# A change to a kernel

A Trainium2 kernel in raw Bass. Each change is traced through the code before it is run; then its result is given, and at the end why.

## The inputs

From the reference program:

~~~python
kernel_name = 'mk_gps_d2_gnn_r8_4cd360'
~~~

The reference program's inputs, by name, type and shape:

~~~text
x: float32 [1250, 512]
src: int32 [41250]
dst: int32 [41250]
L0_gnn_W_self: float32 [512, 512]
L0_gnn_W_neigh: float32 [512, 512]
L0_gnn_bias: float32 [512]
L0_gnn_gamma: float32 [512]
L0_gnn_beta: float32 [512]
L0_mix_Wq: float32 [512, 512]
L0_mix_bq: float32 [512]
L0_mix_Wk: float32 [512, 512]
L0_mix_bk: float32 [512]
L0_mix_Wv: float32 [512, 512]
L0_mix_bv: float32 [512]
L0_ffn_w_gate: float32 [1408, 512]
L0_ffn_w_up: float32 [1408, 512]
L0_ffn_w_down: float32 [512, 1408]
L1_gnn_W_l: float32 [512, 512]
L1_gnn_b_l: float32 [512]
L1_gnn_W_r: float32 [512, 512]
L1_gnn_gamma: float32 [512]
L1_gnn_beta: float32 [512]
L1_mix_w_qkv: float32 [512, 1536]
L1_mix_proj_mat: float32 [8, 64, 64]
L1_mix_w_proj: float32 [512, 512]
L1_mix_b_proj: float32 [512]
L1_ffn_w_gating: float32 [512, 16]
L1_ffn_w1: float32 [16, 512, 256]
L1_ffn_w2: float32 [16, 256, 512]
~~~

## The kernel

This version passes the check below. Parts that the changes do not touch are left out, as marked.

~~~python
from contextlib import ExitStack, contextmanager
import concourse.bass as bass
from concourse import mybir
F32, F16, I32 = mybir.dt.float32, mybir.dt.float16, mybir.dt.int32
ALU, ACT, AX = mybir.AluOpType, mybir.ActivationFunctionType, mybir.AxisListType
ds = bass.ds
N, D, E = 1250, 512, 41250
TP, NT = 125, 10
KT = D // 128
CHUNKS = [(0, 418), (418, 416), (834, 416)]
H, DH = 8, 64
FFN, FT = 1408, 11
NE, HID, CAP = 16, 256, 312
CT = CAP // 3
SLOTS = NE * CAP
A_SCALE, W_SCALE = 16.0, 64.0
UNSCALE = 1.0 / (A_SCALE * W_SCALE)
EPS = 1e-5
PASSES = [(0, 0), (0, 1), (1, 0)]
# ... lines 20 to 30 stand in the diff
        self.eng, self.sem, self.base, self.k = eng, sem, 0, 0
    def mark(self, ins):
        ins.then_inc(self.sem, 1)
        self.k += 1
        return self.base + self.k
    def after(self, mark):
        self.eng.wait_ge(self.sem, mark)
    def step(self, ins):
        self.after(self.mark(ins))
    @contextmanager
    def loop(self, count, marks):
        base = self.base + self.k
        with self.eng.Fori(0, count) as i:
            self.base, self.k = i * marks + base, 0
            yield i
            assert self.k == marks, (self.k, marks)
        self.base, self.k = base + count * marks, 0
class Banks:
    def __init__(self, full, free):
        self.full, self.free, self.before, self.uses, self.count = full, free, {}, {}, [0] * 8
    def stage(self, name, uses):
        self.before[name], self.uses[name] = list(self.count), uses
        for b, n in uses.items():
            self.count[b] += n
    def acquire(self, eng, stage, b, k):
        eng.wait_ge(self.free[b], k + (self.before[stage][b] + 1))
    def filled(self, eng, stage, b, k):
        eng.wait_ge(self.full[b], k + (self.before[stage][b] + 1))
    def emptied(self, eng, stage, b, k):
        eng.wait_ge(self.free[b], k + (self.before[stage][b] + 2))
    def after_products(self, eng, stage):
        for b, n in self.uses[stage].items():
            eng.wait_ge(self.full[b], self.before[stage][b] + n)
    def after_evacuation(self, eng, stage):
        for b, n in self.uses[stage].items():
            eng.wait_ge(self.free[b], self.before[stage][b] + n + 1)
def gps_two_layers(nc, t, out):
    ctx = ExitStack()
    with ctx:
# ... lines 70 to 77 left out
        def at(name, shape, dt, where, offset=0):
            return nc.alloc_sbuf_tensor_at(name, shape, dt, offset=start[where] + offset)
# ... lines 80 to 82 left out
        X = at("X", [TP, NT, D], F32, "X")
        XN = at("XN", [TP, NT, D], F32, "XN")
        XK = at("XK", [TP, 2, NT, D], F16, "XK")
        XT = at("XT", [128, 2, KT, N], F16, "XT")
        MT = at("MT", [128, 2, KT, N], F16, "MT")
        AT = at("AT", [TP, 2, NT, N], F16, "AT")
        W = [at(f"W{s}", [128, 2, 2048], F16, "W", 8192 * s) for s in range(3)]
        STG = [at(f"STG{s}", [128, 2048], F32, "STG", 8192 * s) for s in range(2)]
        def rows(s):
            return W[s][:, :, :].rearrange("p a (k o) -> p a k o", k=KT)
# ... lines 93 to 119 stand in the diff
        GU = at("GU", [128, 2, 2, 2, KT * 128], F16, "BC")
# ... lines 121 to 123 left out
        G = at("G", [128, KT, N], F32, "AT")
# ... lines 125 to 133 left out
        ZB = at("ZB", [128, KT, 2], F32, "BC", 4096)
        IDNS = at("IDNS", [128, 128], F32, "BC", 4128)
        WG = at("WG", [128, KT * NE], F32, "BC", 4640)
        WGS = at("WGS", [128, 2, KT, NE], F16, "BC", 4896)
# ... lines 138 to 144 stand in the diff
        HH = at("HH", [128, 2, 2, 2, CAP], F16, "AT", 4992)
# ... lines 146 to 148 left out
        CARRY = at("CARRY", [TP, NT + 1, 2 * NE], F32, "AT", 38144)
# ... lines 150 to 155 left out
        slots_in = nc.dram_tensor("slots_in", [SLOTS + 2 * N, D], F32).ap()
# ... lines 157 to 167 left out
        IDN = small("IDN", [128, 128], F32)
        ONES = small("ONES", [128, 128], F32)
        ONES16 = small("ONES16", [128, 128], F16)
        TRI16 = small("TRI16", [128, 128], F16)
        IOTA_S = small("IOTA_S", [128, ONE_COL], F16)
        IOTA_D = small("IOTA_D", [128, 128], F16)
# ... lines 174 to 177 left out
        SM8 = small("SM8", [TP, 2, 3, H], F32)
        COL = small("COL", [128, 8, KT], F32)
        KSUM3 = small("KSUM3", [128, KT, 3], F32)
        KMX = small("KMX", [128, 3], F32)
        BK, BL, G1, B1, KMAX, KBIAS, KSUM, KREC = (COL[:, n, :] for n in range(8))
# ... lines 183 to 187 left out
        LOHI = small("LOHI", [128, 2, NT], F32)
        LOHIR = small("LOHIR", [128, 2, NT], F32)
        PLAN = small("PLAN", [1, 3, NT + 1], F32)
        MULT = small("MULT", [1, 32], F32)
        PLANI = small("PLANI", [1, 3, NT + 1], I32)
        EPSC = small("EPSC", [128, 1], F32)
        EPSW = small("EPSW", [128, 1], F32)
        PS = ctx.enter_context(nc.psum_tensor("PS", [128, 8, 512], F32))
        B = [PS[:, b, :] for b in range(8)]
        def sem(name):
            return ctx.enter_context(nc.semaphore(name))
        bank_full = [sem(f"bank{b}_full") for b in range(8)]
# ... lines 200 to 209 stand in the diff
            ("gnn1", {b: 2 for b in range(6)}), ("qk1", {b: 4 for b in range(6)}), ("v1", {6: 5, 7: 5}),
# ... lines 211 to 220 left out
        staged = [sem(f"staged{s}") for s in range(2)]
        high_split = sem("high_split")
        weight_ready = sem("weight_ready")
        stored = sem("stored")
        dve_own, act_own, pool_own = sem("dve_own"), sem("act_own"), sem("pool_own")
        std_ready, xn_ready, xk_high, xk_low, xt_high = (
# ... lines 227 to 249 stand in the diff
            return 16 * sum(stage_slot(m) == stage_slot(n) for m in range(min(n, NU) + 1)) if n < NU else None
        def plan(eng, T):
            lo = eng.value_load(PLANI[0:1, 0, T:T + 1], min_val=0, max_val=ER)
            n = eng.value_load(PLANI[0:1, 1, T:T + 1], min_val=1, max_val=(ER + SEG) // SEG + 1)
            before = eng.value_load(PLANI[0:1, 2, T:T + 1], min_val=0, max_val=NT * ((ER + SEG) // SEG + 1))
            return lo, n, before
# ... lines 256 to 264 left out
        zero_made, zero_stored, scattered, slots_high, relu_made, relu_high, relu_low = (
            sem(n) for n in ("zero_made", "zero_stored", "scattered", "slots_high", "relu_made", "relu_high", "relu_low"))
# ... lines 267 to 279 left out
        def _(sp):
# ... lines 281 to 307 stand in the diff
                if n == 2:
                    bk.after_evacuation(sp, "counts_T")
                    sp.dma_start(counts_low_kept, AT[:, 1, :, :]).then_inc(counts_spilled, 16)
                if n < 2:
                    sp.wait_ge(weight_ready, 4 + n)
                else:
                    sp.wait_ge(ternary, n - 1)
                st = STG[(n + 1) % 2]
                for a in range(2):
# ... lines 317 to 322 stand in the diff
            bk.after_products(sp, "ffn")
            sp.wait_ge(ffn_low, FT)
            sp.dma_start(AT[:, 1, :, :], counts_low_kept).then_inc(counts_back, 16)
            sp.dma_start(WG[:, :].rearrange("p (k e) -> p k e", k=KT), t["L1_ffn_w_gating"].rearrange("(k p) e -> p k e", p=128)).then_inc(route_loaded, 16)
# ... lines 327 to 359 left out
            for i in range(NT):
                sp.wait_ge(y_ready, i + 1)
                sp.dma_start(out[i * TP:(i + 1) * TP, :], X[:, i, :]).then_inc(stored, 16)
            sp.wait_ge(stored, 16 * NT)
        @block.gpsimd
        def _(pool):
# ... lines 366 to 372 stand in the diff
            g.memset(ONES[:, :], 1.0).then_inc(consts_made, 1)
# ... lines 374 to 397 left out
            def keep_low(done):
                with pool.Fori(0, NT) as i:
                    pool.wait_ge(xk_high, i + (done + 1))
                    g.tensor_tensor(XK[:, 1, ds(i, 1), :], XN[:, ds(i, 1), :], XK[:, 0, ds(i, 1), :], ALU.subtract).then_inc(xk_low, 1)
# ... lines 402 to 415 stand in the diff
                _, n, before = plan(pool, T)
                acc = ACCI[T % 2]
                if T >= 2:
# ... lines 419 to 425 stand in the diff
                ones = acc[:, :, ONE_COL:ONE_COL + 1]
# ... lines 427 to 432 stand in the diff
                 .then_inc(quantised, 1)
# ... lines 434 to 490 left out
        def _(act):
            s = nc.scalar
            own = Own(act, act_own)
            def split_high(n):
                act.wait_ge(prescaled, n + 1)
                if n in last_use:
                    bk.after_products(act, last_use[n])
                s.activation(W[unit_slot[n]][:, 0, :], STG[stage_slot(n)][:, :], ACT.Copy).then_inc(high_split, 1)
            def norm_parts(stage, banks, done, std_done, keep):
# ... lines 500 to 503 left out
                with act.Fori(0, NT // 2) as i:
                    for u in range(2):
                        if keep:
                            act.wait_ge(xn_ready, i * 2 + (done + u + 1))
                            s.activation(XK[:, 0, ds(i * 2 + u, 1), :], XN[:, ds(i * 2 + u, 1), :], ACT.Copy).then_inc(xk_high, 1)
                        bk.filled(act, stage, banks[u], i)
                        s.activation(XT[:, 0, :, ds(i * (2 * TP) + u * TP, TP)],
                                     B[banks[u]][:, 0:KT * TP].rearrange("p (k n) -> p k n", k=KT), ACT.Copy).then_inc(xt_high, 1)
# ... lines 512 to 558 stand in the diff
                    for u in range(2):
# ... lines 560 to 688 left out
        def _(pe):
# ... lines 690 to 693 left out
            def sum_products(dst, pairs):
                for n, (a, b) in enumerate(pairs):
                    last = te.matmul(dst, a, b, start=(n == 0), stop=(n == len(pairs) - 1))
                return last
# ... lines 698 to 705 left out
            def by_token(stage, banks, terms, weights_done=0):
                with pe.Fori(0, NT // 2) as i:
                    for u in range(2):
                        bk.acquire(pe, stage, banks[u], i)
                        sum_products(B[banks[u]][:TP, :], [
                            (a[:, pa, k, ds(i * (2 * TP) + u * TP, TP)], w[:, pw, k, :])
                            for a, w, kt in terms for k in range(kt) for pa, pw in PASSES
                        ]).then_inc(bank_full[banks[u]], 1)
            def by_feature(stage, banks, m, terms, use):
                for c, (lo, n) in enumerate(CHUNKS):
                    bk.acquire(pe, stage, banks[c], use)
                    sum_products(B[banks[c]][:, 0:n], [
                        (w[:, pw, k, m * 128:(m + 1) * 128], a[:, pa, k, lo:lo + n])
                        for a, w in terms for k in range(KT) for pw, pa in PASSES
                    ]).then_inc(bank_full[banks[c]], 1)
# ... lines 721 to 775 stand in the diff
                    bk.acquire(pe, "counts_T", b, T)
                    for j in range(min(4, NT - 4 * b)):
                        sb = 4 * b + j
                        last = te.transpose(B[b][:TP, j * TP:(j + 1) * TP], ACC[T % 2][:, sb // 5, sb % 5 * TP:(sb % 5 + 1) * TP],
                                            IDN[:TP, :TP])
# ... lines 781 to 797 stand in the diff
                    counts_transposes(T - 1)
# ... lines 799 to 968 left out
        def _(dve):
            v = nc.vector
            own = Own(dve, dve_own)
            def heads(x):
                return x.rearrange("p (h d) -> p h d", h=H)
            def norm(stage, banks, n, keep_low_waits=None):
# ... lines 975 to 993 left out
                with dve.Fori(0, NT // 2) as i:
                    for u in range(2):
                        dve.wait_ge(xt_high, i * 2 + (NT * (n + (n == 3)) + u + 1))
# ... lines 997 to 1063 stand in the diff
            def per_tile(x):
                return x.unsqueeze(1).to_broadcast([128, NT, 3])
            own.mark(v.scalar_tensor_tensor(RANGE[:, 0, 0, :, :], per_tile(RED[:, 0, :]), 0.5, thr, ALU.add, ALU.is_gt))
            own.step(v.scalar_tensor_tensor(RANGE[:, 0, 1, :, :], per_tile(RED[:, 1, :]), TP - 0.5, thr, ALU.subtract, ALU.is_lt))
            own.step(v.tensor_tensor(RANGE[:, 0, 2, :, :], RANGE[:, 0, 0, :, :], RANGE[:, 0, 1, :, :], ALU.mult))
            for a in range(2):
# ... lines 1070 to 1088 stand in the diff
            own.step(v.tensor_scalar(PLAN[0:1, 0, 0:NT], LOHI[0:1, 0, :], float(ER), None, ALU.min))
# ... lines 1090 to 1095 left out
            for T in range(NT):
# ... lines 1097 to 1103 stand in the diff
                both = I2[:, ds((f + 1) % 2, 1), :, :].rearrange("p a h c -> p (a h c)")
                v.tensor_scalar(LH[:, 0, :], both, int(BASE) - 1, None, ALU.bitwise_and).then_inc(dve_free, 1)
                v.tensor_scalar(LH[:, 1, :], both, 12, None, ALU.logical_shift_right).then_inc(lohi_ready, 1)
# ... lines 1107 to 1113 left out
            for T in range(NT):
                lo, n, before = plan(dve, T)
                own.step(v.tensor_scalar(DREL[:, T % 2, :], DST[:, :], -float(TP * T), None, ALU.add))
# ... lines 1117 to 1128 stand in the diff
            unpack(before + n)
# ... lines 1130 to 1431 left out
~~~

## The check

Each version is built for the chip and then run in the instruction-level simulator with its race detector on. The run must end, and the outputs must be finite and agree with the reference within bounds. A version can fail by a data race, a semaphore race, a deadlock, NaN or inf, wrong values, a read of memory that it has not written, or a refusal by the build. The simulator fills memory that was never written with NaN and refuses most reads of bytes that still belong to an earlier tile.

## Change 1, to the kernel above

~~~diff
--- before.py
+++ after.py
@@ -20,11 +20,13 @@
 EC, ER = 128, E // 128
 NCH = 384
 SEG = 12
-RING = 4
+RING = 6
+SHARE = 4
 BASE = 4096.0
 HS = N // 2
 HW = 314
 ONE_COL = 626
+PER_SEG = 1 + SEG - SEG // SHARE
 FAR = 2048.0
 class Own:
     def __init__(self, eng, sem):
@@ -93,27 +95,29 @@
         BC = at("BC", [TP, 6, D], F32, "BC")
         BQ, BV, BIAS, GAMMA, BETA, BPROJ = (BC[:, n, :] for n in range(6))
         QT = at("QT", [128, KT, N], F32, "XN")
-        V = at("V", [TP, NT, D], F32, "MT")
-        EKT = at("EKT", [128, KT, N], F32, "AT")
-        EK = at("EK", [TP, NT, D], F32, "AT", 20000)
-        QW = at("QW", [TP, 2, D], F32, "AT", 40512)
-        CTX = at("CTX", [128, KT, 128], F32, "AT", 44608)
-        IDX = at("IDX", [128, 2, 3, EC], I32, "AT", 46656)
+        EK = at("EK", [TP, NT, D], F32, "AT")
+        V = at("V", [TP, NT, KT, 130], F32, "AT", 20480)
+        QW = at("QW", [TP, 2, 2, D], F32, "AT", 20480)
+        CTX = at("CTX", [128, KT, 128], F32, "AT", 41280)
+        KTOP = at("KTOP", [TP, D], F32, "AT", 43328)
+        KDIAG = at("KDIAG", [128, KT, 128], F32, "AT", 45376)
+        IDX = at("IDX", [128, 2, 3, EC], I32, "MT", 17408)
         IDXF = at("IDXF", [128, 2, 3, EC], F32, "MT")
-        SRC, SRCV, DST = (at(n, [128, NCH], F32, "MT", 3072 + 1536 * k) for k, n in enumerate(("SRC", "SRCV", "DST")))
-        DREL = at("DREL", [128, 2, NCH], F32, "MT", 7680)
-        I2 = at("I2", [TP, 2, 2, HW], I32, "MT", 10752)
-        TMP = at("TMP", [128, 3, EC], F32, "MT", 15776 + 32)
+        SRC, SRCV, DST, SRCB = (at(n, [128, NCH], F32, "MT", 5024 + 1536 * k) for k, n in enumerate(("SRC", "SRCV", "DST", "SRCB")))
+        DREL = at("DREL", [128, 2, NCH], F16, "MT", 11168)
+        I2 = at("I2", [TP, 2, 2, HW], I32, "MT")
+        TMP = at("TMP", [128, 3, EC], F32, "MT", 12704)
+        ONEHOT_D = at("ONEHOT_D", [128, 2, SEG, 128], F16, "MT", 14240)
         ONEHOT_S = at("ONEHOT_S", [128, RING, 2 * HW], F16, "XN")
-        ONEHOT_D = at("ONEHOT_D", [128, RING, 128], F16, "XN", 5056)
-        ACC = [at(f"ACC{n}", [TP, 2, 2 * HW], F32, "XN", 6080 + 5024 * n) for n in range(2)]
-        ACCI = [at(f"ACCI{n}", [TP, 2, 2 * HW], I32, "XN", 6080 + 5024 * n) for n in range(2)]
-        RANGE = at("RANGE", [128, 2, 3, NT, 3], F32, "XN", 16128)
+        AWAY = at("AWAY", [128, ONE_COL], F32, "XN", 7552)
+        ACC = [at(f"ACC{n}", [TP, 2, 2 * HW], F32, "XN", 10080 + 5024 * n) for n in range(2)]
+        ACCI = [at(f"ACCI{n}", [TP, 2, 2 * HW], I32, "XN", 10080 + 5024 * n) for n in range(2)]
+        RANGE = at("RANGE", [128, 2, 3, NT, 3], F32, "AT", 47424)
         LH = at("LH", [TP, 2, 2 * HW], I32, "W", 16384)
         DG = at("DG", [128, N], F32, "XN")
         DIAG = at("DIAG", [TP, NT, TP], F32, "XN", 5024)
         MTMP = at("MTMP", [128, 2, 3, 418], F32, "XN", 10048)
-        STEPS = at("STEPS", [1, NT, 32], F32, "XN", 17504)
+        STEPS = at("STEPS", [1, NT, 32], F32, "AT", 48160)
         HT = at("HT", [128, 2, FT, N], F16, "XN")
         GATED = at("GATED", [128, 3, 418], F32, "XN", 55008)
         WD = at("WD", [128, 2, FT, D], F16, "W")
@@ -138,7 +142,7 @@
         GSTATS = at("GSTATS", [128, KT, 3, 6], F32, "BC", 5152)
         GMV = at("GMV", [128, KT, 2], F32, "BC", 5440)
         GCOL = at("GCOL", [128, 4, KT], F32, "BC", 5472)
-        ZERO = at("ZERO", [128, 512], F32, "MT")
+        ZERO = at("ZERO", [128, 512], F32, "STG", 1536 * 4)
         XET = at("XET", [128, 2, 2, KT, CAP], F16, "XK")
         XE = at("XE", [CT, 2, 3, D], F32, "MT")
         HTMP = at("HTMP", [128, 2, 2 * CAP], F32, "AT")
@@ -200,10 +204,9 @@
         bank_free = [sem(f"bank{b}_free") for b in range(8)]
         bk = Banks(bank_full, bank_free)
         stages = [
-            ("ln0_T", {0: 5, 1: 5}), ("mix_q", {2: 5, 3: 5}), ("mix_qT", {4: 5, 5: 5}),
-            ("mix_k", {0: 2, 1: 2, 6: 2, 7: 2, 4: 2, 5: 2}), ("mix_kT", {2: 5, 3: 5}),
-            ("mix_v", {0: 5, 1: 5}), ("mix_ctx", {2: 1}), ("mix_out", {3: 5, 4: 5}),
-            ("edges", {0: 1, 1: 1}), ("counts_T", {0: 10, 1: 10, 2: 10}),
+            ("ln0_T", {0: 5, 1: 5}), ("mix_k", {6: 5, 7: 5}), ("mix_kmax", {4: 1}), ("edges", {0: 1, 1: 1}), ("mix_kbias", {7: 1}), ("mix_q", {2: 5, 3: 5}), ("mix_qT", {4: 5, 5: 5}),
+            ("mix_v", {0: 5, 1: 5}), ("mix_ctx", {6: 1, 7: 1}), ("mix_out", {2: 5, 3: 5}),
+            ("counts_T", {0: 10, 1: 10, 2: 10}),
             ("deg0", {0: 1, 1: 1, 2: 1}), ("agg0", {b: 2 for b in range(6)}), ("gnn0", {6: 5, 7: 5}),
             ("ln1_T", {0: 5, 1: 5}), ("ffn_scale", {6: 2 * FT, 7: FT}), ("ffn", {b: FT for b in range(6)}),
             ("down", {6: 5, 7: 5}), ("ln2_T", {2: 5, 3: 5}), ("deg1", {0: 1, 1: 1, 2: 1}), ("agg1", {b: 2 for b in range(6)}),
@@ -227,23 +230,24 @@
             sem("std_ready"), sem("xn_ready"), sem("xk_high"), sem("xk_low"), sem("xt_high"))
         var_ready = sem("var_ready")
         q_shifted, q_exp, q_soft = sem("q_shifted"), sem("q_exp"), sem("q_soft")
-        kbias_ready = sem("kbias_ready")
-        ctx_ready = sem("ctx_ready")
+        k_seen, ktop_ready, kdiag_ready, kbias_ready, k_shifted, k_exp = (
+            sem(n) for n in ("k_seen", "ktop_ready", "kdiag_ready", "kbias_ready", "k_shifted", "k_exp"))
         edges_loaded, edges_float = sem("edges_loaded"), sem("edges_float")
         lohi_local, lohi_all, plan_ready = sem("lohi_local"), sem("lohi_all"), sem("plan_ready")
         dve_free = sem("dve_free")
-        onehot_ready, onehot_free = sem("onehot_ready"), sem("onehot_free")
+        onehot_ready, onehot_free, away_ready, act_onehot_ready = (
+            sem(n) for n in ("onehot_ready", "onehot_free", "away_ready", "act_onehot_ready"))
         seg_int, lohi_ready, acc_added = sem("seg_int"), sem("lohi_ready"), sem("acc_added")
         counts_high, deg_ready, diag_ready = sem("counts_high"), sem("deg_ready"), sem("diag_ready")
         mean_raw, mean_high, mean_ready = sem("mean_raw"), sem("mean_high"), sem("mean_ready")
         x1_ready = sem("x1_ready")
         beta_added, gnn_var, gnn_std = sem("beta_added"), sem("gnn_var"), sem("gnn_std")
         qkv = t["L1_mix_w_qkv"]
-        units = [t["L0_mix_WqT"], t["L0_mix_WkT"], t["L0_mix_WvT"], t["L0_gnn_W_selfT"], t["L0_gnn_W_neighT"],
+        units = [t["L0_mix_WkT"], t["L0_mix_WqT"], t["L0_mix_WvT"], t["L0_gnn_W_selfT"], t["L0_gnn_W_neighT"],
                  t["L1_gnn_W_lT"], t["L1_gnn_W_rT"], qkv[:, 0:D], qkv[:, D:2 * D], qkv[:, 2 * D:], t["L1_mix_w_proj"]]
         NU = len(units)
         unit_slot = [0, 1, 2, 0, 1, 0, 1, 2, 0, 1, 2]
-        last_use = {3: "mix_q", 4: "mix_k", 5: "down", 6: "down", 7: "down", 8: "gnn1", 9: "gnn1", 10: "qk1"}
+        last_use = {3: "mix_k", 4: "mix_q", 5: "down", 6: "down", 7: "down", 8: "gnn1", 9: "gnn1", 10: "qk1"}
         def stage_slot(n):
             return n % 2 if n < 5 else (n + 1) % 2
         def staged_count(n):
@@ -281,27 +285,25 @@
             for n in range(2):
                 sp.dma_start(X[:, 5 * n:5 * n + 5, :], t["x"].rearrange("(t p) d -> p t d", p=TP)[:, 5 * n:5 * n + 5, :])\
                   .then_inc(x_loaded[n], 16)
+            def load_weight(n):
+                sl = stage_slot(n)
+                sp.dma_start(STG[sl][:, :].rearrange("p (k o) -> p k o", k=KT), units[n].rearrange("(k p) o -> p k o", p=128))\
+                  .then_inc(staged[sl], 16)
+            load_weight(0)
             for dst, name in ((BQ, "L0_mix_bq"), (BV, "L0_mix_bv"), (BIAS, "L0_gnn_bias"), (GAMMA, "L0_gnn_gamma"),
                               (BETA, "L0_gnn_beta"), (BPROJ, "L1_mix_b_proj")):
                 sp.dma_start(dst, t[name].partition_broadcast(TP)).then_inc(small_loaded, 16)
             for dst, name in ((BK, "L0_mix_bkC"), (BL, "L1_gnn_b_lC"), (G1, "L1_gnn_gammaC"), (B1, "L1_gnn_betaC")):
                 sp.dma_start(dst, t[name]).then_inc(small_loaded, 16)
+            load_weight(1)
             sp.wait_ge(edges_loaded, 1)
             for a, name in enumerate(("src", "dst")):
                 e = t[name]
                 sp.dma_start(IDX[:, a, 0:2, :], e[0:256 * EC].rearrange("(g p e) -> p g e", p=128, e=EC)).then_inc(edges_loaded, 16)
                 sp.dma_start(IDX[0:ER - 256, a, 2, :], e[256 * EC:ER * EC].rearrange("(p e) -> p e", e=EC)).then_inc(edges_loaded, 16)
                 sp.dma_start(IDX[ER - 256:ER - 255, a, 2, 0:E - ER * EC], e[ER * EC:E].rearrange("(p e) -> p e", p=1)).then_inc(edges_loaded, 16)
-            sp.wait_ge(zero_made, 1)
-            sp.dma_start(slots_in[0:SLOTS, :].rearrange("(p r) d -> p r d", p=128),
-                         ZERO[:, :].unsqueeze(1).to_broadcast([128, SLOTS // 128, D])).then_inc(zero_stored, 16)
-            def load_weight(n):
-                sl = stage_slot(n)
-                sp.dma_start(STG[sl][:, :].rearrange("p (k o) -> p k o", k=KT), units[n].rearrange("(k p) o -> p k o", p=128))\
-                  .then_inc(staged[sl], 16)
-            for n in range(5):
-                if n >= 2:
-                    sp.wait_ge(weight_ready, n - 1)
+            for n in (2, 3, 4):
+                sp.wait_ge(weight_ready, n - 1)
                 load_weight(n)
             wide = [t[x].rearrange("(k p) f -> p k f", p=128) for x in ("L0_ffn_w_gateT", "L0_ffn_w_upT")]
             for n in range(FT):
@@ -317,6 +319,11 @@
                     sp.dma_start(st[:, a * 512:(a + 1) * 512].rearrange("p (k f) -> p k f", k=KT), wide[a][:, :, n * 128:(n + 1) * 128])\
                       .then_inc(ffn_staged[n % 2], 16)
                 sp.dma_start(st[:, 1024:1536], t["L0_ffn_w_downT"][n * 128:(n + 1) * 128, :]).then_inc(ffn_staged[n % 2], 16)
+                if n == 3:
+                    sp.wait_ge(zero_made, 1)
+                    sp.dma_start(slots_in[0:SLOTS, :].rearrange("(p r) d -> p r d", p=128),
+                                 ZERO[:, :].unsqueeze(1).to_broadcast([128, SLOTS // 128, D])).then_inc(zero_stored, 16)
+            sp.wait_ge(zero_stored, 16)
             for n in (5, 6):
                 sp.wait_ge(ternary, FT - 1 + n - 5)
                 load_weight(n)
@@ -366,7 +373,6 @@
             g = nc.gpsimd
             own = Own(pool, pool_own)
             g.memset(IDX[:, :, 2, :], -1).then_inc(edges_loaded, 1)
-            g.memset(ZERO[:, :], 0.0).then_inc(zero_made, 1)
             own.step(g.memset(IDN[:, :], 0.0))
             g.affine_select(out=IDN[:, :], in_=IDN[:, :], compare_op=ALU.not_equal, fill=1.0, base=0,
                             pattern=[[-1, 128]], channel_multiplier=1).then_inc(consts_made, 1)
@@ -402,14 +408,17 @@
             split_low(0)
             keep_low(0)
             split_low(1)
+            pool.wait_ge(kbias_ready, 1)
+            with pool.Fori(0, NT) as i:
+                g.tensor_tensor(EK[:, ds(i, 1), :], EK[:, ds(i, 1), :], KTOP[:, :].unsqueeze(1), ALU.add).then_inc(k_shifted, 1)
             for n in (2, 3, 4):
                 split_low(n)
+            pool.wait_ge(lohi_local, 1)
+            g.partition_all_reduce(LOHIR[:, :, :].rearrange("p a t -> p (a t)"), LOHI[:, :, :].rearrange("p a t -> p (a t)"), 128,
+                                   bass.bass_isa.ReduceOp.max).then_inc(lohi_all, 1)
             bk.after_evacuation(pool, "mix_out")
             with pool.Fori(0, NT) as i:
                 g.tensor_tensor(X[:, ds(i, 1), :], X[:, ds(i, 1), :], BETA.unsqueeze(1), ALU.add).then_inc(beta_added, 1)
-            pool.wait_ge(lohi_local, 1)
-            g.partition_all_reduce(LOHIR[:, :, :].rearrange("p a t -> p (a t)"), LOHI[:, :, :].rearrange("p a t -> p (a t)"), 128,
-                                   bass.bass_isa.ReduceOp.max).then_inc(lohi_all, 1)
             pool.wait_ge(plan_ready, 1)
             pool.sem_inc(acc_added, 2)
             for T in range(NT):
@@ -419,7 +428,7 @@
                     bk.filled(pool, "counts_T", 2, T - 2)
                 own.step(g.memset(acc[:, :, :], 0))
                 with pool.Fori(0, n) as i:
-                    pool.wait_ge(lohi_ready, before + i + 3)
+                    pool.wait_ge(lohi_ready, before + i + 4)
                     pool.wait_ge(acc_added, before + i + 2)
                     g.tensor_tensor(acc[:, :, :], acc[:, :, :], LH[:, :, :], ALU.add).then_inc(acc_added, 1)
                 pool.wait_ge(acc_added, before + n + 2)
@@ -427,6 +436,7 @@
                 own.step(g.tensor_tensor(ones[:, 0, :], ones[:, 0, :], ones[:, 1, :], ALU.add))
                 own.step(g.tensor_copy(DEG[:, T:T + 1], ones[:, 0, :]))
                 g.tensor_copy(ACC[T % 2][:, :, :], acc[:, :, :]).then_inc(deg_ready, 1)
+            g.memset(ZERO[:, :], 0.0).then_inc(zero_made, 1)
             def quantise(n, par):
                 pool.wait_ge(ternary, n + 1)
                 g.tensor_tensor(QUANT[:, par, :, :], TERN[:, :, :], QUANT[:, par, :, :], ALU.mult)\
@@ -512,47 +522,70 @@
             split_high(0)
             norm_parts("ln0_T", (0, 1), 0, 0, True)
             split_high(1)
-            split_high(2)
+            with act.Fori(0, NT // 2) as i:
+                for u in range(2):
+                    act.wait_ge(k_seen, i * 2 + (u + 1))
+                    s.activation(EK[:, ds(i * 2 + u, 1), :], B[6 + u][:TP, :].unsqueeze(1), ACT.Copy, scale=UNSCALE).then_inc(bank_free[6 + u], 1)
+            act.wait_ge(edges_loaded, 97)
+            s.activation(IDXF[:, :, :, :], IDX[:, :, :, :], ACT.Copy).then_inc(edges_float, 1)
+            bk.filled(act, "mix_kbias", 7, 0)
+            act.wait_ge(ktop_ready, 1)
+            s.activation(KTOP[:, :], B[7][:TP, :], ACT.Copy).then_inc(kbias_ready, 1)
+            act.wait_ge(kbias_ready, 1)
+            act.sem_inc(bank_free[7], 1)
+            bk.after_evacuation(act, "mix_k")
+            def q_exps(i):
+                for u in range(2):
+                    act.wait_ge(q_shifted, i * 2 + (u + 1))
+                    s.activation(QW[:, i % 2, u, :], QW[:, i % 2, u, :], ACT.Exp).then_inc(q_exp, 1)
             act.wait_ge(xk_low, NT)
-            with act.Fori(0, NT // 2) as i:
-                for u in range(2):
-                    act.wait_ge(q_shifted, i * 2 + (u + 1))
-                    s.activation(QW[:, u, :], QW[:, u, :], ACT.Exp).then_inc(q_exp, 1)
+            q_exps(0)
+            for i in range(NT // 2):
+                if i + 1 < NT // 2:
+                    q_exps(i + 1)
                 for u in range(2):
                     bk.filled(act, "mix_qT", 4 + u, i)
-                    s.activation(QT[:, :, ds(i * (2 * TP) + u * TP, TP)],
-                                 B[4 + u][:, 0:KT * TP].rearrange("p (k n) -> p k n", k=KT), ACT.Copy)\
+                    s.activation(QT[:, :, (2 * i + u) * TP:(2 * i + u + 1) * TP], B[4 + u][:, 0:KT * TP].rearrange("p (k n) -> p k n", k=KT), ACT.Copy)\
                      .then_inc(bank_free[4 + u], 1)
+                if i == 0:
+                    split_high(2)
+            with act.Fori(0, NT) as i:
+                act.wait_ge(k_shifted, i + 1)
+                s.activation(EK[:, ds(i, 1), :], EK[:, ds(i, 1), :], ACT.Exp).then_inc(k_exp, 1)
             split_high(3)
-            for m in range(KT):
-                act.wait_ge(kbias_ready, m + 1)
-                for c, (lo, n) in enumerate(CHUNKS):
-                    b = (0, 1, 6, 7, 4, 5)[3 * (m % 2) + c]
-                    s.activation(EKT[:, m, lo:lo + n], B[b][:, 0:n], ACT.Exp, bias=KBIAS[:, m:m + 1], scale=UNSCALE,
-                                 accum_out=KSUM3[:, m, c:c + 1]).then_inc(bank_free[b], 1)
             split_high(4)
-            with act.Fori(0, NT // 2) as i:
-                for u in range(2):
-                    bk.filled(act, "mix_kT", 2 + u, i)
-                    s.activation(EK[:, ds(i * 2 + u, 1), :], B[2 + u][:TP, :].rearrange("p (a n) -> p a n", a=1), ACT.Copy)\
-                     .then_inc(bank_free[2 + u], 1)
             def counts_high_part(T):
                 for b in range(3):
                     n = min(4, NT - 4 * b)
                     bk.filled(act, "counts_T", b, T)
                     s.activation(AT[:, 0, 4 * b:4 * b + n, T * TP:(T + 1) * TP], B[b][:TP, 0:n * TP].rearrange("p (s d) -> p s d", s=n),
                                  ACT.Copy).then_inc(counts_high, 1)
+            def as_integers(f):
+                act.wait_ge(onehot_free, f * SEG + RING)
+                act.wait_ge(lohi_ready, f + 1)
+                s.activation(I2[:, ds((f + 1) % 2, 1), :, :].rearrange("p a h c -> p (a h) c"),
+                             PS[:TP, ds((f + 1) % 2 * 2 + 4, 2), 0:HW], ACT.Copy).then_inc(seg_int, 1)
             act.wait_ge(plan_ready, 1)
+            act.sem_inc(act_onehot_ready, 1)
             bk.after_evacuation(act, "mix_out")
             for T in range(NT):
-                _, n, before = plan(act, T)
+                lo_act, n, before = plan(act, T)
+                lo = lo_act
                 with act.Fori(0, n) as i:
-                    act.wait_ge(onehot_free, (before + i) * SEG + (SEG + RING))
-                    act.wait_ge(lohi_ready, before + i + 1)
-                    s.activation(I2[:, ds((before + i) % 2, 1), :, :].rearrange("p a h c -> p (a h) c"),
-                                 PS[:TP, ds((before + i) % 2 * 2 + 4, 2), 0:HW], ACT.Copy).then_inc(seg_int, 1)
+                    first = nc.s_assert_within(lo + i * SEG, 0, NCH - SEG, skip_runtime_bounds_check_because="the plan's last segment starts before the last chunk")
+                    for j in range(SHARE - 1, SEG, SHARE):
+                        act.wait_ge(onehot_free, (before + i) * SEG + (j + 1))
+                        act.wait_ge(act_onehot_ready, (before + i) * (SEG // SHARE) + (j // SHARE + 1))
+                        s.activation(AWAY[:, :], IOTA_S[:, :], ACT.Abs, bias=SRCB[:, ds(first + j, 1)], scale=SRCV[:, ds(first + j, 1)])\
+                         .then_inc(away_ready, 1)
+                        act.wait_ge(away_ready, (before + i) * (SEG // SHARE) + (j // SHARE + 1))
+                        s.activation(ONEHOT_S[:, j % RING, 0:ONE_COL], AWAY[:, :], ACT.Relu, bias=SRCV[:, ds(first + j, 1)], scale=-1.0)\
+                         .then_inc(act_onehot_ready, 1)
+                        if j == SHARE - 1:
+                            as_integers(before + i)
                 if T:
                     counts_high_part(T - 1)
+            as_integers(before + n)
             counts_high_part(NT - 1)
             def means_high(stage):
                 with act.Fori(0, KT // 2) as i:
@@ -721,55 +754,57 @@
             normed_T("ln0_T", (0, 1), 0)
             bk.after_evacuation(pe, "ln0_T")
             pe.wait_ge(weight_ready, 1)
-            def q_transposes(i):
-                for u in range(2):
-                    tt = 2 * i + u
-                    pe.wait_ge(q_soft, tt + 1)
-                    bk.acquire(pe, "mix_qT", 4 + u, i)
-                    for k in range(KT):
-                        last = te.transpose(B[4 + u][:, k * TP:(k + 1) * TP], QW[:, u, k * 128:(k + 1) * 128],
-                                            IDN[:TP, :TP])
-                    last.then_inc(bank_full[4 + u], 1)
-            with pe.Fori(0, NT // 2) as i:
-                for u in range(2):
-                    bk.acquire(pe, "mix_q", 2 + u, i)
-                    sum_products(B[2 + u][:TP, :], [
-                        (XT[:, pa, k, ds(i * (2 * TP) + u * TP, TP)], rows(0)[:, pw, k, :])
-                        for k in range(KT) for pa, pw in PASSES
-                    ]).then_inc(bank_full[2 + u], 1)
-                q_transposes(i)
-            pe.wait_ge(weight_ready, 2)
-            for m in range(KT):
-                by_feature("mix_k", (0, 1, 6) if m % 2 == 0 else (7, 4, 5), m, [(XT, rows(1))], m // 2)
-            pe.wait_ge(weight_ready, 3)
-            by_token("mix_v", (0, 1), [(XT, rows(2), KT)])
-            bk.after_evacuation(pe, "mix_k")
-            for i in range(NT):
-                bk.acquire(pe, "mix_kT", 2 + i % 2, i // 2)
-                for k in range(KT):
-                    last = te.transpose(B[2 + i % 2][:TP, k * 128:(k + 1) * 128], EKT[:, k, i * TP:(i + 1) * TP], IDN[:, :])
-                last.then_inc(bank_full[2 + i % 2], 1)
-            bk.after_evacuation(pe, "mix_v")
-            bk.after_evacuation(pe, "mix_kT")
-            bk.acquire(pe, "mix_ctx", 2, 0)
-            for m in range(KT):
-                last = sum_products(B[2][:, m * 128:(m + 1) * 128], [
-                    (EK[:, i, m * 128:(m + 1) * 128], V[:, i, m * 128:(m + 1) * 128]) for i in range(NT)])
-            last.then_inc(bank_full[2], 1)
-            bk.after_evacuation(pe, "mix_qT")
-            bk.after_evacuation(pe, "mix_ctx")
-            for i in range(NT):
-                bk.acquire(pe, "mix_out", 3 + i % 2, i // 2)
-                for m in range(KT):
-                    last = te.matmul(B[3 + i % 2][:TP, m * 128:(m + 1) * 128], QT[:, m, i * TP:(i + 1) * TP],
-                                     CTX[:, m, :], start=True, stop=True)
-                last.then_inc(bank_full[3 + i % 2], 1)
+            by_token("mix_k", (6, 7), [(XT, rows(0), KT)])
+            pe.wait_ge(k_seen, NT)
+            bk.acquire(pe, "mix_kmax", 4, 0)
+            for k in range(KT):
+                last = te.transpose(B[4][:, k * TP:(k + 1) * TP], KTOP[:, k * 128:(k + 1) * 128], IDN[:TP, :TP])
+            last.then_inc(bank_full[4], 1)
             pe.wait_ge(edges_float, 1)
             for a in range(2):
                 bk.acquire(pe, "edges", a, 0)
                 for gg in range(3):
                     last = te.transpose(B[a][:, gg * EC:(gg + 1) * EC], IDXF[:, a, gg, :], IDN[:, :])
                 last.then_inc(bank_full[a], 1)
+            pe.wait_ge(kdiag_ready, 1)
+            bk.acquire(pe, "mix_kbias", 7, 0)
+            te.matmul(B[7][:TP, :], ONES[:, :TP], KDIAG[:, :, :].rearrange("p k c -> p (k c)"), start=True, stop=True).then_inc(bank_full[7], 1)
+            def q_pair(i):
+                for u in range(2):
+                    bk.acquire(pe, "mix_q", 2 + u, i)
+                    sum_products(B[2 + u][:TP, :], [
+                        (XT[:, pa, k, (2 * i + u) * TP:(2 * i + u + 1) * TP], rows(1)[:, pw, k, :])
+                        for k in range(KT) for pa, pw in PASSES
+                    ]).then_inc(bank_full[2 + u], 1)
+            pe.wait_ge(weight_ready, 2)
+            q_pair(0)
+            for i in range(NT // 2):
+                if i + 1 < NT // 2:
+                    q_pair(i + 1)
+                for u in range(2):
+                    pe.wait_ge(q_soft, 2 * i + u + 1)
+                    bk.acquire(pe, "mix_qT", 4 + u, i)
+                    for k in range(KT):
+                        last = te.transpose(B[4 + u][:, k * TP:(k + 1) * TP], QW[:, i % 2, u, k * 128:(k + 1) * 128], IDN[:TP, :TP])
+                    last.then_inc(bank_full[4 + u], 1)
+            pe.wait_ge(weight_ready, 3)
+            by_token("mix_v", (0, 1), [(XT, rows(2), KT)])
+            bk.after_evacuation(pe, "mix_v")
+            pe.wait_ge(k_exp, NT)
+            for b in (6, 7):
+                bk.acquire(pe, "mix_ctx", b, 0)
+                for m in (2 * (b - 6), 2 * (b - 6) + 1):
+                    last = sum_products(B[b][:, m % 2 * 256:m % 2 * 256 + 130], [
+                        (EK[:, i, m * 128:(m + 1) * 128], V[:, i, m, :]) for i in range(NT)])
+                last.then_inc(bank_full[b], 1)
+            bk.after_evacuation(pe, "mix_qT")
+            bk.after_evacuation(pe, "mix_ctx")
+            for i in range(NT):
+                bk.acquire(pe, "mix_out", 2 + i % 2, i // 2)
+                for m in range(KT):
+                    last = te.matmul(B[2 + i % 2][:TP, m * 128:(m + 1) * 128], QT[:, m, i * TP:(i + 1) * TP],
+                                     CTX[:, m, :], start=True, stop=True)
+                last.then_inc(bank_full[2 + i % 2], 1)
             def counts_transposes(T):
                 pe.wait_ge(deg_ready, T + 1)
                 for b in range(3):
@@ -781,17 +816,20 @@
                     last.then_inc(bank_full[b], 1)
             pe.wait_ge(plan_ready, 1)
             pe.sem_inc(onehot_free, RING)
-            pe.sem_inc(seg_int, 2)
+            pe.sem_inc(seg_int, 1)
             bk.after_evacuation(pe, "mix_out")
             for T in range(NT):
                 _, n, before = plan(pe, T)
                 with pe.Fori(0, n) as i:
                     pe.wait_ge(seg_int, before + i + 1)
                     for j in range(SEG):
-                        pe.wait_ge(onehot_ready, (before + i) * (2 * SEG) + (2 * j + 2))
+                        if j % SHARE == SHARE - 1:
+                            pe.wait_ge(act_onehot_ready, (before + i) * (SEG // SHARE) + (j // SHARE + 2))
+                        else:
+                            pe.wait_ge(onehot_ready, (before + i) * PER_SEG + (j - j // SHARE + 2))
                         for h in range(2):
                             last = te.matmul(PS[:, ds((before + i) % 2 * 2 + (4 + h), 1), 0:HW].rearrange("p a c -> p (a c)"),
-                                             ONEHOT_D[:, j % RING, :], ONEHOT_S[:, j % RING, h * HW:(h + 1) * HW],
+                                             ONEHOT_D[:, ds((before + i) % 2, 1), j, :].rearrange("p a c -> p (a c)"), ONEHOT_S[:, j % RING, h * HW:(h + 1) * HW],
                                              start=(j == 0), stop=(j == SEG - 1))
                         last.then_inc(onehot_free, 1)
                 if T:
@@ -997,67 +1035,64 @@
                         cols = ds(i * (2 * TP) + u * TP, TP)
                         v.scalar_tensor_tensor(XT[:, 1, :, cols], B[banks[u]][:, 0:KT * TP].rearrange("p (k n) -> p k n", k=KT),
                                                1.0, XT[:, 0, :, cols], ALU.mult, ALU.subtract).then_inc(bank_free[banks[u]], 1)
+            v.memset(KTOP[:, :], -3e38).then_inc(ktop_ready, 1)
             norm("ln0_T", (0, 1), 0)
             dve.wait_ge(small_loaded, 160)
-            with own.loop(NT // 2, 6) as i:
+            with dve.Fori(0, NT // 2) as i:
+                for u in range(2):
+                    bk.filled(dve, "mix_k", 6 + u, i)
+                    dve.wait_ge(k_seen, i * 2 + u) if u else dve.wait_ge(ktop_ready, 1)
+                    v.tensor_tensor(KTOP[:, :], B[6 + u][:TP, :], KTOP[:, :], ALU.max).then_inc(k_seen, 1)
+            bk.filled(dve, "mix_kmax", 4, 0)
+            own.step(v.tensor_reduce(KMAX, B[4][:, 0:KT * TP].rearrange("p (k n) -> p k n", k=KT), AX.X, ALU.max))
+            v.scalar_tensor_tensor(KMAX, KMAX, UNSCALE, BK, ALU.mult, ALU.add).then_inc(bank_free[4], 1)
+            bk.after_evacuation(dve, "mix_kmax")
+            own.step(v.tensor_tensor(KBIAS, BK, KMAX, ALU.subtract))
+            v.tensor_tensor(KDIAG[:, :, :], IDN[:, :].unsqueeze(1).to_broadcast([128, KT, 128]),
+                            KBIAS.unsqueeze(2).to_broadcast([128, KT, 128]), ALU.mult).then_inc(kdiag_ready, 1)
+            bk.filled(dve, "edges", 1, 0)
+            v.tensor_copy(DST[:, :], B[1][:, 0:NCH]).then_inc(bank_free[1], 1)
+            bk.filled(dve, "edges", 0, 0)
+            own.mark(v.tensor_copy(SRC[:, :], B[0][:, 0:NCH]))
+            v.tensor_scalar(SRCV[:, :], B[0][:, 0:NCH], float(HS), BASE - 1.0, ALU.is_ge, ALU.mult).then_inc(bank_free[0], 1)
+            bk.after_evacuation(dve, "edges")
+            own.step(v.tensor_scalar(SRCV[:, :], SRCV[:, :], 1.0, None, ALU.add))
+            tmp = TMP[:, :, :].rearrange("p g e -> p (g e)")
+            own.step(v.tensor_scalar(tmp, SRC[:, :], float(HS), float(HS), ALU.is_ge, ALU.mult))
+            own.step(v.tensor_tensor(SRC[:, :], SRC[:, :], tmp, ALU.subtract))
+            own.step(v.scalar_tensor_tensor(SRCB[:, :], SRC[:, :], -1.0, SRCV[:, :], ALU.mult, ALU.mult))
+            def q_shift(i):
+                qw = QW[:, i % 2, :, :]
                 for u in range(2):
                     bk.filled(dve, "mix_q", 2 + u, i)
-                    bk.acquire(dve, "mix_qT", 4 + u, i)
-                    ins = v.scalar_tensor_tensor(QW[:, u, :], B[2 + u][:TP, :], UNSCALE, BQ, ALU.mult, ALU.add)
-                    ins.then_inc(bank_free[2 + u], 1)
-                for u in range(2):
-                    dve.wait_ge(bank_free[2 + u], i + (bk.before["mix_q"][2 + u] + 2))
-                    m = own.mark(v.tensor_reduce(SM8[:, u, 0, :], heads(QW[:, u, :]), AX.X, ALU.max))
+                    if i >= 2:
+                        bk.filled(dve, "mix_qT", 4 + u, i - 2)
+                    v.scalar_tensor_tensor(qw[:, u, :], B[2 + u][:TP, :], UNSCALE, BQ, ALU.mult, ALU.add).then_inc(bank_free[2 + u], 1)
+                for u in range(2):
+                    bk.emptied(dve, "mix_q", 2 + u, i)
+                    m = own.mark(v.tensor_reduce(SM8[:, u, 0, :], heads(qw[:, u, :]), AX.X, ALU.max))
                 own.after(m)
                 for u in range(2):
-                    v.tensor_tensor(heads(QW[:, u, :]), heads(QW[:, u, :]), SM8[:, u, 0, :].unsqueeze(2).to_broadcast([TP, H, DH]),
+                    v.tensor_tensor(heads(qw[:, u, :]), heads(qw[:, u, :]), SM8[:, u, 0, :].unsqueeze(2).to_broadcast([TP, H, DH]),
                                     ALU.subtract).then_inc(q_shifted, 1)
+            q_shift(0)
+            for i in range(NT // 2):
+                if i + 1 < NT // 2:
+                    q_shift(i + 1)
+                qw = QW[:, i % 2, :, :]
                 for u in range(2):
                     dve.wait_ge(q_exp, i * 2 + (u + 1))
-                    m = own.mark(v.tensor_reduce(SM8[:, u, 1, :], heads(QW[:, u, :]), AX.X, ALU.add))
+                    m = own.mark(v.tensor_reduce(SM8[:, u, 1, :], heads(qw[:, u, :]), AX.X, ALU.add))
                 own.after(m)
                 for u in range(2):
                     m = own.mark(v.reciprocal(SM8[:, u, 2, :], SM8[:, u, 1, :]))
                 own.after(m)
                 for u in range(2):
-                    v.scalar_tensor_tensor(heads(QW[:, u, :]), heads(QW[:, u, :]), DH ** -0.5,
+                    v.scalar_tensor_tensor(heads(qw[:, u, :]), heads(qw[:, u, :]), DH ** -0.5,
                                            SM8[:, u, 2, :].unsqueeze(2).to_broadcast([TP, H, DH]), ALU.mult, ALU.mult)\
                      .then_inc(q_soft, 1)
-            for m in range(KT):
-                for c, (lo, n) in enumerate(CHUNKS):
-                    b = (0, 1, 6, 7, 4, 5)[3 * (m % 2) + c]
-                    bk.filled(dve, "mix_k", b, m // 2)
-                    mm = own.mark(v.tensor_reduce(KMX[:, c:c + 1], B[b][:, 0:n], AX.X, ALU.max))
-                own.after(mm)
-                own.step(v.tensor_reduce(KMAX[:, m:m + 1], KMX[:, :], AX.X, ALU.max))
-                own.step(v.scalar_tensor_tensor(KMAX[:, m:m + 1], KMAX[:, m:m + 1], UNSCALE, BK[:, m:m + 1], ALU.mult, ALU.add))
-                v.tensor_tensor(KBIAS[:, m:m + 1], BK[:, m:m + 1], KMAX[:, m:m + 1], ALU.subtract).then_inc(kbias_ready, 1)
-            with dve.Fori(0, NT // 2) as i:
-                for u in range(2):
-                    bk.filled(dve, "mix_v", u, i)
-                    v.scalar_tensor_tensor(V[:, ds(i * 2 + u, 1), :], B[u][:TP, :].rearrange("p (a d) -> p a d", a=1), UNSCALE, BV.rearrange("p (a d) -> p a d", a=1), ALU.mult, ALU.add)\
-                     .then_inc(bank_free[u], 1)
-            bk.after_evacuation(dve, "mix_k")
-            own.step(v.tensor_reduce(KSUM, KSUM3[:, :, :], AX.X, ALU.add))
-            own.mark(v.reciprocal(KREC, KSUM))
-            own.step(v.memset(CTX[:, :, :], 0.0))
-            bk.filled(dve, "mix_ctx", 2, 0)
-            for hh in range(2):
-                p = slice(64 * hh, 64 * hh + 64)
-                last = v.tensor_tensor(CTX[p, :, p], B[2][p, :].rearrange("p (m d) -> p m d", m=KT)[:, :, p],
-                                KREC[p, :].unsqueeze(2).to_broadcast([64, KT, 64]), ALU.mult)
-                last.then_inc(bank_free[2] if hh else dve_own, 1)
-            own.k += 1
-            with dve.Fori(0, NT // 2) as i:
-                for u in range(2):
-                    bk.filled(dve, "mix_out", 3 + u, i)
-                    v.tensor_tensor(X[:, ds(i * 2 + u, 1), :], B[3 + u][:TP, :].rearrange("p (a d) -> p a d", a=1), X[:, ds(i * 2 + u, 1), :], ALU.add)\
-                     .then_inc(bank_free[3 + u], 1)
-            dve.wait_ge(edges_loaded, 97)
-            own.step(v.tensor_copy(IDXF[:, :, :, :], IDX[:, :, :, :]))
-            v.tensor_scalar(TMP[:, :, :], IDXF[:, 1, :, :], 0.0, 2.0 * N, ALU.is_lt, ALU.mult).then_inc(edges_float, 1)
             own.mark(v.tensor_reduce(RED[:, 0, :], IDXF[:, 1, :, :], AX.X, ALU.max))
-            dve.wait_ge(edges_float, 1)
+            own.step(v.tensor_scalar(TMP[:, :, :], IDXF[:, 1, :, :], 0.0, 2.0 * N, ALU.is_lt, ALU.mult))
             own.step(v.tensor_tensor(TMP[:, :, :], TMP[:, :, :], IDXF[:, 1, :, :], ALU.add))
             own.step(v.tensor_reduce(RED[:, 1, :], TMP[:, :, :], AX.X, ALU.min))
             thr = THR[:, :].unsqueeze(2).to_broadcast([128, NT, 3])
@@ -1070,19 +1105,13 @@
                 m = own.mark(v.tensor_tensor(RANGE[:, 1, a, :, :], RANGE[:, 0, 2, :, :], per_tile(CID[:, a, :]), ALU.mult))
             own.after(m)
             v.tensor_reduce(LOHI[:, :, :], RANGE[:, 1, 0:2, :, :], AX.X, ALU.max).then_inc(lohi_local, 1)
-            bk.filled(dve, "edges", 1, 0)
-            v.tensor_copy(DST[:, :], B[1][:, 0:NCH]).then_inc(bank_free[1], 1)
-            bk.filled(dve, "edges", 0, 0)
-            own.mark(v.tensor_copy(SRC[:, :], B[0][:, 0:NCH]))
-            v.tensor_scalar(SRCV[:, :], B[0][:, 0:NCH], float(HS), BASE - 1.0, ALU.is_ge, ALU.mult).then_inc(bank_free[0], 1)
-            bk.after_evacuation(dve, "edges")
-            own.step(v.tensor_scalar(SRCV[:, :], SRCV[:, :], 1.0, None, ALU.add))
-            tmp = TMP[:, :, :].rearrange("p g e -> p (g e)")
-            own.step(v.tensor_scalar(tmp, SRC[:, :], float(HS), float(HS), ALU.is_ge, ALU.mult))
-            own.step(v.tensor_tensor(SRC[:, :], SRC[:, :], tmp, ALU.subtract))
-            own.mark(v.memset(ONEHOT_S[:, :, ONE_COL:ONE_COL + 1], 1.0))
-            own.mark(v.memset(ONEHOT_S[:, :, ONE_COL + 1:2 * HW], 0.0))
-            own.step(v.memset(I2[:, :, :, :], 0))
+            bk.after_products(dve, "mix_qT")
+            own.step(v.memset(V[:, :, :, 128:130], 1.0))
+            with dve.Fori(0, NT // 2) as i:
+                for u in range(2):
+                    bk.filled(dve, "mix_v", u, i)
+                    v.scalar_tensor_tensor(V[:, ds(i * 2 + u, 1), :, 0:128].rearrange("p a k c -> p (a k) c"), B[u][:TP, :].rearrange("p (k c) -> p k c", k=KT),
+                                           UNSCALE, BV.rearrange("p (k c) -> p k c", k=KT), ALU.mult, ALU.add).then_inc(bank_free[u], 1)
             dve.wait_ge(lohi_all, 1)
             own.mark(v.memset(PLAN[:, :, :], 0.0))
             own.step(v.tensor_scalar(LOHI[0:1, 0, :], LOHIR[0:1, 0, :], -1.0, 512.0, ALU.mult, ALU.add))
@@ -1097,7 +1126,22 @@
                 own.step(v.tensor_tensor(PLAN[0:1, 2, T + 1:T + 2], PLAN[0:1, 2, T:T + 1], PLAN[0:1, 1, T:T + 1], ALU.add))
             v.tensor_copy(PLANI[:, :, :], PLAN[:, :, :]).then_inc(plan_ready, 1)
             dve.wait_ge(plan_ready, 1)
-            dve.sem_inc(lohi_ready, 1)
+            dve.sem_inc(lohi_ready, 2)
+            own.step(v.memset(CTX[:, :, :], 0.0))
+            bk.after_products(dve, "mix_ctx")
+            contexts = PS[:, 6:8, :].rearrange("p b (a c) -> p (b a) c", a=2)
+            own.step(v.reciprocal(KREC.unsqueeze(2), contexts[:, :, 128:129]))
+            for hh in range(2):
+                p = slice(64 * hh, 64 * hh + 64)
+                v.tensor_tensor(CTX[p, :, p], contexts[p, :, p], KREC[p, :].unsqueeze(2).to_broadcast([64, KT, 64]), ALU.mult)\
+                 .then_inc(bank_free[6 + hh], 1)
+            with dve.Fori(0, NT // 2) as i:
+                for u in range(2):
+                    bk.filled(dve, "mix_out", 2 + u, i)
+                    v.tensor_tensor(X[:, ds(i * 2 + u, 1), :], B[2 + u][:TP, :].rearrange("p (a d) -> p a d", a=1), X[:, ds(i * 2 + u, 1), :], ALU.add)\
+                     .then_inc(bank_free[2 + u], 1)
+            own.mark(v.memset(ONEHOT_S[:, :, ONE_COL:ONE_COL + 1], 1.0))
+            own.step(v.memset(ONEHOT_S[:, :, ONE_COL + 1:2 * HW], 0.0))
             def unpack(f):
                 dve.wait_ge(seg_int, f + 2)
                 dve.wait_ge(acc_added, f + 1)
@@ -1117,12 +1161,17 @@
                 with dve.Fori(0, n) as i:
                     first = nc.s_assert_within(lo + i * SEG, 0, NCH - SEG, skip_runtime_bounds_check_because="the plan's last segment starts before the last chunk")
                     for j in range(SEG):
+                        if j % SHARE == SHARE - 1:
+                            continue
                         dve.wait_ge(onehot_free, (before + i) * SEG + (j + 1))
-                        v.tensor_scalar(ONEHOT_D[:, j % RING, :], IOTA_D[:, :], DREL[:, T % 2, ds(first + j, 1)], None, ALU.is_equal)\
-                         .then_inc(onehot_ready, 1)
+                        if j == 0:
+                            v.tensor_tensor(ONEHOT_D[:, ds((before + i) % 2, 1), :, :].rearrange("p a s c -> p (a s) c"),
+                                            IOTA_D[:, :].unsqueeze(1).to_broadcast([128, SEG, 128]),
+                                            DREL[:, T % 2, ds(first, SEG)].unsqueeze(2).to_broadcast([128, SEG, 128]), ALU.is_equal)\
+                             .then_inc(onehot_ready, 1)
                         v.tensor_scalar(ONEHOT_S[:, j % RING, 0:ONE_COL], IOTA_S[:, :], SRC[:, ds(first + j, 1)],
                                         SRCV[:, ds(first + j, 1)], ALU.is_equal, ALU.mult).then_inc(onehot_ready, 1)
-                        if j == SEG // 2:
+                        if j == SEG - 2:
                             unpack(before + i)
                 if T >= 2:
                     counts_low(T - 2)
~~~

### Trace

1. Hunks in order.
- Constants: RING 4 to 6; new SHARE = 4 and PER_SEG = 1 + 12 - 3 = 10.
- Buffers: EK, V, QW, CTX, KTOP, KDIAG, RANGE and STEPS go into AT. IDX, I2, DREL, TMP, SRCB and ONEHOT_D go into MT. AWAY and ACC go into XN. ZERO goes into the tail of STG slot 0.
- Stages: mix_k (6,7), mix_kmax (4), mix_kbias (7) and the earlier edges (0,1) come before mix_q. mix_ctx is on 6,7 and mix_out on 2,3.
- Semaphores: k_seen, ktop_ready, kdiag_ready, kbias_ready, k_shifted, k_exp, away_ready, act_onehot_ready.
- Sync queue: weights load earlier; the zero store comes after FFN load 3.
- Pool: shifts EK by KTOP; waits `before + i + 4`; memsets ZERO late.
- ScalarE: copies K out, copies edges to float, takes exponentials in pairs, builds every fourth one-hot.
- TensorE: new K, Q, context and one-hot order.
- VectorE: running maximum in KTOP, paired Q work, V with ones columns, one-hots for three chunks of four.

2. Space in AT. EK takes 0 to 20480. V takes 10*4*130*4 = 20800 and ends at 41280. CTX ends at 43328, KTOP at 45376, KDIAG at 47424, RANGE at 48144. STEPS runs from 48160 to 49440. The old AT tensor has 50000 bytes, so this fits.

MT: ONEHOT_D runs from 14240 to 20384 and IDX from 17408 to 20480. The old V already used 10*512*4 = 20480 there, so the region holds that much.

XN: ONEHOT_S takes 6*1256 = 7536, AWAY runs from 7552 to 10056, and ACC ends at 20128. These fit under 20480.

3. Does QW (20480 to 28672) collide with V? VectorE's ones memset follows `bk.after_products(dve, "mix_qT")`, so the last transpose has read QW. That line closes it.

4. The K maximum, first trips. `v.memset(KTOP[:, :], -3e38).then_inc(ktop_ready, 1)` writes KTOP. The loop then runs `v.tensor_tensor(KTOP[:, :], B[6 + u][:TP, :], KTOP[:, :], ALU.max).then_inc(k_seen, 1)`, which reads and writes the whole of KTOP each time.
- i=0, u=0: waits bank_full[6] and ktop_ready >= 1. The memset is complete. k_seen becomes 1.
- i=0, u=1: waits bank_full[7] and k_seen >= 1. Ordered. k_seen becomes 2.
- i=1, u=0: waits bank_full[6] for the second product, then `dve.wait_ge(ktop_ready, 1)`, which has held since the memset. No wait for k_seen >= 2.

Does anything else order (1,0) after the KTOP write of (0,1)?

5. Following the bank wait. The second product in bank 6 needs `bk.acquire(pe, stage, banks[u], i)`, that is bank_free[6] >= 2 at i=1. That count comes from ScalarE's copy of bank 6 at i=0, which waited `k_seen` >= 1, the maximum of (0,0). ScalarE's wait for k_seen >= 2 comes afterwards and releases bank 7 only. So the chain into (1,0) carries (0,0) and never (0,1).

Middle trip, i=3, u=0: the chain carries k_seen >= 5, while (2,1) gives 6. Last trip, i=4, u=0: it carries 7, while (3,1) gives 8. The gap repeats on four trips.

6. Can VectorE's queue order close it? The Trainium skill's Vector engine page says the pipeline drain does not make a same-engine read-after-write safe: without a semaphore, part of the earlier result was read stale. It lists one intervening Vector instruction as removing the effect, but between (0,1) and (1,0) stand only waits and the loop's branch, which are sequencer work. The page's held rule compares start quadrants; every operand here starts at partition 0, so it gives no hold. The code agrees: `Own.step` waits on nearly every dependent Vector pair, and u=1 has its own k_seen wait. This is an unordered write and read of KTOP, and an unordered write after write.

7. The following steps. KMAX reduces bank 4, then `bk.after_evacuation(dve, "mix_kmax")` orders KBIAS. KDIAG gives a row of -max*UNSCALE through the ones matmul. TensorE waits `k_seen, NT` before transposing KTOP, so the final value is ordered for it. ScalarE overwrites KTOP only after bank 7 of mix_kbias is full, which is after those transposes. Closed.

8. VectorE and ScalarE both read banks 6 and 7 of mix_k. ScalarE waits `k_seen, i * 2 + (u + 1)`, after VectorE's read of the same bank. No bank collision.

9. Segment counters. as_integers(0) reads banks 6 and 7, holding old context and K values; its unpack gives lohi_ready = 3. Pool's first add waits 4, the unpack of segment 0, so the stale part is dropped. TensorE at segment 2 waits seg_int >= 3, which is 1 + as_integers(0) + as_integers(1); banks 4 and 5 are then free. as_integers(2) waits lohi_ready >= 3, after unpack(0) read that I2 half. These counts agree.

10. Two engines increment seg_int. as_integers(0) needs onehot_free >= 6, which `pe.sem_inc(onehot_free, RING)` gives just before `pe.sem_inc(seg_int, 1)`. ScalarE's increment is therefore not ordered after TensorE's. TensorE's wait for 1 follows its own increment in program order and VectorE's wait for 2 needs both, so the values come out right; whether a checker objects is less certain. It is met later than step 6.

11. One-hots. ONEHOT_D for segment g waits onehot_free >= 12g + 1, that is 12g - 5 products, past segment g-2. AWAY is rewritten only after act_onehot_ready. Relu(SRCV - |SRCV*iota - SRC*SRCV|) gives SRCV at a match and zero elsewhere. DREL in fp16 holds integers of size at most 1250, exactly.

12. ZERO. Its bytes are the last 2048 of STG slot 0; FFN loads fill columns 0 to 1535, and unit 5 follows `sp.wait_ge(zero_stored, 16)`. split_low's body is left out, so its reading of slot 0 is not judged.

13. Weighing. The KTOP read at (i,0) for i >= 1 has no wait on the write at (i-1,1); it sits early in the program and holds on every schedule. The seg_int matter is later and doubtful. The forecast is that the race detector reports the running maximum on KTOP as a data race.

Verdict before the run: it fails with a data race (chance of passing: 12 in 100).

### Result

The version failed with a data race.

~~~text
RaceCondition: Single-core race (core 0)
READ(KTOP_66) without proper synchronization with prior op WRITE(KTOP_66) which is DVE instruction #45, but this READ is only synchronized with DVE instructions through #44.
Prior Instruction I-11362 : DVE TensorTensor wait:S[k_seen]>=R[DVE_tmp_11359] out=[dt.float32@KTOP_66_set:[[512, 125], [1, 512]]] in=[dt.float32@PS_set+3584:[[4096, 125], [1, 512]], dt.float32@KTOP_66_set:[[512, 125], [1, 512]]] op=AluOpType.max  update:S[k_seen]++1
Current Instruction I-11355 : DVE TensorTensor wait:S[ktop_ready]>=1 out=[dt.float32@KTOP_66_set:[[512, 125], [1, 512]]] in=[dt.float32@PS_set+3072:[[4096, 125], [1, 512]], dt.float32@KTOP_66_set:[[512, 125], [1, 512]]] op=AluOpType.max  update:S[k_seen]++1
~~~

## Trying a fix

Step 6 names the fault: the READ with wait ktop_ready>=1 is the u=0 maximum, and DVE instruction #45, waiting on k_seen, is the earlier u=1 maximum. The u=0 branch must also wait for k_seen >= 2i. Step 10's unordered seg_int increment is mended alongside.

~~~diff
--- before.py
+++ after.py
@@ -816,6 +816,6 @@
                     last.then_inc(bank_full[b], 1)
             pe.wait_ge(plan_ready, 1)
+            pe.sem_inc(seg_int, 1)
             pe.sem_inc(onehot_free, RING)
-            pe.sem_inc(seg_int, 1)
             bk.after_evacuation(pe, "mix_out")
             for T in range(NT):
@@ -1042,5 +1042,6 @@
                 for u in range(2):
                     bk.filled(dve, "mix_k", 6 + u, i)
-                    dve.wait_ge(k_seen, i * 2 + u) if u else dve.wait_ge(ktop_ready, 1)
+                    dve.wait_ge(ktop_ready, 1)
+                    dve.wait_ge(k_seen, i * 2 + u)
                     v.tensor_tensor(KTOP[:, :], B[6 + u][:TP, :], KTOP[:, :], ALU.max).then_inc(k_seen, 1)
             bk.filled(dve, "mix_kmax", 4, 0)
~~~

Every maximum now waits for the previous one: k_seen is 2i + u just before trip (i, u), so the count is reachable and the first wait is for zero. With seg_int raised before onehot_free, ScalarE's first as_integers follows TensorE's increment. No count or buffer changes, so a deadlock is unlikely. The remaining risk is a later race over reused bytes or in left-out lines, such as split_low beside ZERO. Chance of passing: 76 in 100.

The patched version passed the check.

The pass confirms that the added `k_seen` wait closes the reported fault; the patched version was not run on a chip. It is a cure, and it gives up only the freedom of a u=0 maximum to start before its predecessor has finished. The `seg_int` swap was not tested alone, and the printed report does not concern it.

## Why change 1 failed

Program order on the Vector engine does not by itself make a later read of an earlier write safe, as the Trainium skill's Vector engine page has it, and here no wait that covers the earlier write stood between the two. Before the change each chunk's maximum went to its own column of `KMX`, and `own.after(mm)` stood before the reduction over them. The page's measured stale reads are of a per-partition statistic used as a scalar operand and of the tail of a tile just written, so harm on a chip is possible here but not shown.

The trace in hindsight. Steps 4 to 6 decided it.

Step 2 is right in "so the region holds that much": the old V began at offset 0 of MT and took 20480 bytes. The step does not say that IDX (17408 to 20480) lies over ONEHOT_D (14240 to 20384). By the printed lines that is harmless: ScalarE's float copy reads IDX last, before the plan.

The `seg_int` doubt of step 10 changes no value: TensorE's increment precedes its own wait in program order, and VectorE's first wait needs both increments. In the earlier order ScalarE's increment was ordered after neither TensorE's wait for 1 nor TensorE's increment. The swap orders it after TensorE's increment; the printed report names only `KTOP`. Step 12 left one point, the read of slot 0 by `split_low`, to left-out lines.

To carry over. When a loop carries one accumulator from trip to trip, check the wait of the first access in a trip against the last write of the trip before, not only the waits within a trip.
